# A change to a kernel

A Trainium2 kernel in Tile. Each change is traced through the code before it is run; then its result is given, and at the end why.

## The kernel

This version passes the check below.

~~~python
import math
from contextlib import ExitStack
import concourse.bass as bass
import concourse.tile as tile
from concourse import mybir
from concourse.masks import make_identity
from concourse._compat import with_exitstack
F32 = mybir.dt.float32
I32 = mybir.dt.int32
AF = mybir.ActivationFunctionType
ALU = mybir.AluOpType
AX = mybir.AxisListType
ROUND = 12582912.0
TWO_PI = 6.283185
EPS = 1e-5
@with_exitstack
def kernel_body(
    ctx: ExitStack,
    tc: tile.TileContext,
    x: bass.AP,
    proj: bass.AP,
    Wq: bass.AP,
    bq: bass.AP,
    Wk: bass.AP,
    bk: bass.AP,
    Wv: bass.AP,
    bv: bass.AP,
    Wo: bass.AP,
    bo: bass.AP,
    W1: bass.AP,
    b1: bass.AP,
    W2: bass.AP,
    b2: bass.AP,
    Wr: bass.AP,
    br: bass.AP,
    out: bass.AP,
):
    nc = tc.nc
    B, L, D = x.shape
    P = 128
    DH, M = proj.shape
    H = D // DH
    NC = L // P
    E, _, FF = W1.shape
    NF = FF // P
    NJ = 32 // DH
    NG = P // 32
    const = ctx.enter_context(tc.tile_pool(name="const", bufs=1))
    io = ctx.enter_context(tc.tile_pool(name="io", bufs=2))
    seq = ctx.enter_context(tc.tile_pool(name="seq", bufs=2))
    small = ctx.enter_context(tc.tile_pool(name="small", bufs=3))
    rpool = ctx.enter_context(tc.tile_pool(name="rpool", bufs=2))
    feat = ctx.enter_context(tc.tile_pool(name="feat", bufs=3))
    hpool = ctx.enter_context(tc.tile_pool(name="hpool", bufs=3))
    ps_p = ctx.enter_context(tc.tile_pool(name="ps_p", bufs=1, space=bass.MemoryType.PSUM))
    ps_a = ctx.enter_context(tc.tile_pool(name="ps_a", bufs=2, space=bass.MemoryType.PSUM))
    ps_f = ctx.enter_context(tc.tile_pool(name="ps_f", bufs=2, space=bass.MemoryType.PSUM))
    def mm(*args, **kwargs):
        tc.keep_in_program_order(nc.tensor.matmul(*args, **kwargs))
    def tr(*args):
        tc.keep_in_program_order(nc.tensor.transpose(*args))
    def abank(name):
        return ps_a.tile([P, 512], F32, tag="a", name=name)
    def fbank(name):
        return ps_f.tile([P, 512], F32, tag="f", name=name)
    xs = {}
    def load_x(b):
        t = io.tile([P, NC, D], F32, tag="x", name=f"x_{b}")
        nc.sync.dma_start(out=t, in_=x[b].rearrange("(p c) d -> p c d", c=NC))
        xs[b] = t
    load_x(0)
    wnat = const.tile([P, 4, D], F32, name="wnat")
    for i, w in enumerate((Wq, Wk, Wv, Wo)):
        nc.scalar.dma_start(out=wnat[:, i, :], in_=w)
    ident = const.tile([P, P], F32, name="ident")
    make_identity(nc, ident)
    magic = const.tile([P, 1], F32, name="magic")
    nc.gpsimd.memset(magic, ROUND)
    halfpi = const.tile([P, 1], F32, name="halfpi")
    nc.gpsimd.memset(halfpi, math.pi / 2)
    eps = const.tile([P, 1], F32, name="eps")
    nc.gpsimd.memset(eps, EPS)
    mask = const.tile([P, NJ], F32, name="mask")
    nc.vector.tensor_reduce(
        mask, ident.rearrange("p (g j d) -> p j g d", j=NJ, d=DH), AX.XY, ALU.add
    )
    prep = const.tile([P, M], F32, name="prep")
    for h in range(H):
        nc.sync.dma_start(out=prep[DH * h : DH * (h + 1), :], in_=proj)
    pbd = const.tile([P, NJ * M], F32, name="pbd")
    nc.vector.tensor_tensor(
        pbd.rearrange("p (j m) -> p j m", m=M),
        prep.unsqueeze(1).to_broadcast([P, NJ, M]),
        mask.unsqueeze(2).to_broadcast([P, NJ, M]),
        ALU.mult,
    )
    NB = E * NF
    brow = const.tile([NB + 2, P], F32, name="brow")
    nc.scalar.dma_start(out=brow[0:NB, :], in_=b1.rearrange("e (c f) -> (e c) f", f=P))
    nc.scalar.dma_start(out=brow[NB : NB + 1, :], in_=bq.unsqueeze(0))
    nc.scalar.dma_start(out=brow[NB + 1 : NB + 2, :], in_=bk.unsqueeze(0))
    bvb = const.tile([P, D], F32, name="bvb")
    nc.gpsimd.dma_start(out=bvb, in_=bv.partition_broadcast(P))
    bob = const.tile([P, D], F32, name="bob")
    nc.gpsimd.dma_start(out=bob, in_=bo.partition_broadcast(P))
    brb = const.tile([P, E], F32, name="brb")
    nc.gpsimd.dma_start(out=brb, in_=br.partition_broadcast(P))
    wr = const.tile([P, E], F32, name="wr")
    nc.gpsimd.dma_start(out=wr, in_=Wr)
    b2s = const.tile([E, D], F32, name="b2s")
    nc.gpsimd.dma_start(out=b2s, in_=b2)
    desc = const.tile([P, NC, E], F32, name="desc")
    for e in range(E):
        nc.gpsimd.memset(desc[:, :, e : e + 1], float(E - e))
    w1s = const.tile([P, E, FF], F32, name="w1s")
    w2s = const.tile([P, E, NF, D], F32, name="w2s")
    for e in range(E):
        nc.sync.dma_start(out=w1s[:, e, :], in_=W1[e])
        nc.sync.dma_start(out=w2s[:, e, :, :], in_=W2[e].rearrange("(c p) d -> p c d", p=P))
    wps = fbank("wps")
    for i in range(4):
        tr(wps[:, ts(i)], wnat[:, i, :], ident)
    wT = const.tile([P, 4, D], F32, name="wT")
    nc.vector.tensor_copy(wT.rearrange("p i d -> p (i d)"), wps)
    bps = fbank("bps")
    tr(bps[:, 0 : NB + 2], brow, ident[: NB + 2, : NB + 2])
    bcol = const.tile([P, NB + 2], F32, name="bcol")
    nc.vector.tensor_copy(bcol, bps[:, 0 : NB + 2])
    def transposed(src, name, tag):
        ps = fbank(name + "_ps")
        for c in range(NC):
            tr(ps[:, ts(c)], src[:, c, :], ident)
        t = seq.tile([P, NC * P], F32, tag=tag, name=name)
        nc.vector.tensor_copy(t, ps)
        return t
    def front(p, name):
        pf = p.rearrange("p g n -> p (g n)")
        f = feat.tile([P, 2, NG * 512], F32, tag="f", name="f" + name)
        r = rpool.tile([P, NG * 512], F32, tag="r", name="r" + name)
        nc.scalar.activation(r, pf, AF.Identity, bias=magic, scale=1.0)
        nc.vector.scalar_tensor_tensor(r, r, ROUND, pf, ALU.subtract, ALU.subtract)
        nc.vector.tensor_scalar(
            f[:, 1, :].bitcast(I32), r.bitcast(I32), 0x7FFFFFFF, None, ALU.bitwise_and
        )
        return r, f
    def back(r, f):
        nc.scalar.activation(f[:, 0, :], r, AF.Sin, scale=-TWO_PI)
        nc.scalar.activation(f[:, 1, :], f[:, 1, :], AF.Sin, bias=halfpi, scale=-TWO_PI)
    def layernorm(z, dst):
        st = small.tile([P, NC, 6], F32, tag="st", name="st")
        mv = small.tile([P, NC, 2], F32, tag="mv", name="mv")
        for c in range(NC):
            nc.vector.bn_stats(st[:, c, :], z[:, c, :])
            nc.vector.bn_aggr(mv[:, c, :], st[:, c, :])
        ve = small.tile([P, NC], F32, tag="ve", name="ve")
        nc.vector.tensor_scalar(ve, mv[:, :, 1], EPS, None, ALU.add)
        sd = small.tile([P, NC], F32, tag="sd", name="sd")
        nc.scalar.activation(sd, mv[:, :, 1], AF.Sqrt, bias=eps, scale=1.0)
        rs = small.tile([P, NC], F32, tag="rs", name="rs")
        nc.vector.reciprocal(rs, sd)
        nw = small.tile([P, NC], F32, tag="nw", name="nw")
        nc.vector.tensor_tensor(nw, rs, rs, ALU.mult)
        nc.vector.tensor_tensor(nw, nw, ve, ALU.mult)
        nc.vector.tensor_scalar(nw, nw, -0.5, 1.5, ALU.mult, ALU.add)
        nc.vector.tensor_tensor(rs, rs, nw, ALU.mult)
        for c in range(NC):
            nc.vector.tensor_scalar(
                dst[:, c, :], z[:, c, :], mv[:, c, 0:1], rs[:, c : c + 1], ALU.subtract, ALU.mult
            )
    def route(yT, b):
        lps = fbank(f"lps_{b}")
        for c in range(NC):
            mm(
                lps[:, E * c : E * (c + 1)], yT[:, ts(c)], wr, start=True, stop=True
            )
        shape = [P, NC, E]
        def wide(a):
            return a.unsqueeze(2).to_broadcast(shape)
        def stile(tag):
            return small.tile(shape, F32, tag=tag, name=f"{tag}_{b}")
        def col(tag):
            return small.tile([P, NC], F32, tag=tag, name=f"{tag}_{b}")
        lg = stile("lg")
        nc.vector.tensor_tensor(
            lg,
            lps[:, 0 : NC * E].rearrange("p (c e) -> p c e", e=E),
            brb.unsqueeze(1).to_broadcast(shape),
            ALU.add,
        )
        def first_max(src, n):
            m = col(f"m{n}")
            nc.vector.tensor_reduce(m, src, AX.X, ALU.max)
            q = stile(f"q{n}")
            nc.vector.tensor_tensor(q, src, wide(m), ALU.is_equal)
            nc.vector.tensor_tensor(q, q, desc, ALU.mult)
            qm = col(f"qm{n}")
            nc.vector.tensor_reduce(qm, q, AX.X, ALU.max)
            oh = stile(f"oh{n}")
            nc.vector.tensor_tensor(oh, q, wide(qm), ALU.is_equal)
            return m, oh
        m1, oh1 = first_max(lg, 1)
        l2 = stile("l2")
        nc.vector.scalar_tensor_tensor(l2, oh1, -3e38, lg, ALU.mult, ALU.add)
        _, oh2 = first_max(l2, 2)
        ex = stile("ex")
        nc.vector.tensor_tensor(ex, lg, wide(m1), ALU.subtract)
        nc.scalar.activation(ex, ex, AF.Exp)
        nc.vector.tensor_tensor(oh1, oh1, oh2, ALU.add)
        nc.vector.tensor_tensor(ex, ex, oh1, ALU.mult)
        s = col("sum")
        nc.vector.tensor_reduce(s, ex, AX.X, ALU.add)
        rs = col("rsum")
        nc.vector.reciprocal(rs, s)
        w = seq.tile(shape, F32, tag="w", name=f"w_{b}")
        nc.vector.tensor_tensor(w, ex, wide(rs), ALU.mult)
        return w
    def prepare(b):
        xt = xs.pop(b)
        if b + 1 < B:
            load_x(b + 1)
        xT = transposed(xt, f"xT_{b}", "xT")
        scale = 1.0 / (2.0 * math.pi * math.sqrt(DH))
        qkT = []
        for i, nm in enumerate("qk"):
            ps = fbank(f"{nm}ps_{b}")
            mm(ps, wT[:, i, :], xT, start=True, stop=True)
            t = seq.tile([P, L], F32, tag=nm + "T", name=f"{nm}T_{b}")
            nc.vector.tensor_scalar(t, ps, bcol[:, NB + i : NB + i + 1], scale, ALU.add, ALU.mult)
            qkT.append(t)
        vps = fbank(f"vps_{b}")
        for c in range(NC):
            mm(vps[:, ts(c)], xT[:, ts(c)], wT[:, 2, :], start=True, stop=True)
        v = seq.tile([P, NC, D], F32, tag="v", name=f"v_{b}")
        nc.vector.tensor_tensor(
            v,
            vps.rearrange("p (c d) -> p c d", d=D),
            bvb.unsqueeze(1).to_broadcast([P, NC, D]),
            ALU.add,
        )
        xb = seq.tile([P, NC, D], F32, tag="xb", name=f"xb_{b}")
        nc.gpsimd.tensor_tensor(xb, xt, bob.unsqueeze(1).to_broadcast([P, NC, D]), ALU.add)
        return qkT[0], qkT[1], v, xb
    def keys_matmul(s, c):
        p = ps_p.tile([P, NG, 512], F32, tag="p", name=f"pk_{s.b}_{c}")
        for g in range(NG):
            r0 = 32 * g
            mm(
                p[:, g, :], s.kT[r0 : r0 + 32, ts(c)], pbd[r0 : r0 + 32, :], start=True, stop=True
            )
        return p
    def queries_matmul(s, j):
        p = ps_p.tile([P, NG, 512], F32, tag="p", name=f"pq_{s.b}_{j}")
        for g in range(NG):
            r0 = 32 * g
            mm(
                p[:, g, :], pbd[r0 : r0 + 32, ts(j)], s.qT[r0 : r0 + 32, :], start=True, stop=True
            )
        return p
    def keys_values(s, c, f):
        if c == 0:
            s.kvT = [abank(f"kvT_{s.b}_{cs}") for cs in range(2)]
        for cs in range(2):
            for g in range(NG):
                r0 = 32 * g
                mm(
                    s.kvT[cs][r0 : r0 + 32, :],
                    s.v[:, c, r0 : r0 + 32],
                    f[:, cs, 512 * g : 512 * (g + 1)],
                    start=(c == 0),
                    stop=(c == NC - 1),
                )
    def mask_kv(s):
        s.kvm = []
        for cs in range(2):
            kvm = small.tile([P, NJ, M], F32, tag="kvm", name=f"kvm_{s.b}_{cs}", bufs=2)
            nc.vector.scalar_tensor_tensor(
                kvm,
                s.kvT[cs].rearrange("p (j m) -> p j m", m=M),
                1.0 / M,
                mask.unsqueeze(2).to_broadcast([P, NJ, M]),
                ALU.mult,
                ALU.mult,
            )
            s.kvm.append(kvm)
    def transpose_kv(s):
        s.kv = seq.tile([P, 2, NJ, D], F32, tag="kv", name=f"kv_{s.b}")
        for cs in range(2):
            ps = fbank(f"kvps_{s.b}_{cs}")
            for j in range(NJ):
                tr(ps[:, ts(j)], s.kvm[cs][:, j, :], ident)
            nc.vector.tensor_copy(s.kv[:, cs, :, :].rearrange("p j d -> p (j d)"), ps)
    def queries(s, j, f):
        if j == 0:
            s.oT = abank(f"oT_{s.b}")
        for cs in range(2):
            for g in range(NG):
                r0 = 32 * g
                mm(
                    s.oT[r0 : r0 + 32, :],
                    s.kv[:, cs, j, r0 : r0 + 32],
                    f[:, cs, 512 * g : 512 * (g + 1)],
                    start=(j == 0 and cs == 0),
                    stop=(j == NJ - 1 and cs == 1),
                )
    def evict_out(s):
        s.aT = seq.tile([P, L], F32, tag="aT", name=f"aT_{s.b}")
        nc.vector.tensor_copy(s.aT, s.oT)
    def finish(b, xb, aT):
        zps = fbank(f"zps_{b}")
        for c in range(NC):
            mm(zps[:, ts(c)], aT[:, ts(c)], wT[:, 3, :], start=True, stop=True)
        z = seq.tile([P, NC, D], F32, tag="z", name=f"z_{b}")
        nc.vector.tensor_tensor(z, zps.rearrange("p (c d) -> p c d", d=D), xb, ALU.add)
        y = seq.tile([P, NC, D], F32, tag="y", name=f"y_{b}")
        layernorm(z, y)
        yield
        yT = transposed(y, f"yT_{b}", "yT")
        yield
        w = route(yT, b)
        yield
        tps = fbank(f"tps_{b}")
        for c in range(NC):
            tr(tps[0:E, ts(c)], w[:, c, :], ident)
        wTt = seq.tile([E, L], F32, tag="wTt", name=f"wTt_{b}")
        nc.vector.tensor_copy(wTt, tps[0:E, :])
        yield
        cps = fbank(f"cps_{b}")
        for c in range(NC):
            mm(cps[:, ts(c)], wTt[:, ts(c)], b2s, start=True, stop=True)
        acc = seq.tile([P, NC, D], F32, tag="acc", name=f"acc_{b}")
        nc.vector.tensor_tensor(acc, cps.rearrange("p (c d) -> p c d", d=D), y, ALU.add)
        waiting.append(experts(b, yT, w, acc))
        yield
    def experts(b, yT, w, acc):
        hTs = {}
        def hidden(e):
            hT = hTs[e] = hpool.tile([P, NF, L], F32, tag="hT", name=f"hT_{b}_{e}")
            for fc in range(NF):
                hps = fbank(f"hps_{b}_{e}_{fc}")
                mm(hps, w1s[:, e, ts(fc)], yT, start=True, stop=True)
                bias = bcol[:, e * NF + fc : e * NF + fc + 1]
                if fc % 2:
                    nc.scalar.activation(hT[:, fc, :], hps, AF.Relu, bias=bias, scale=1.0)
                else:
                    nc.vector.tensor_scalar(hT[:, fc, :], hps, bias, 0.0, ALU.add, ALU.max)
                yield
        yield from hidden(0)
        for e in range(E):
            if e + 1 < E:
                yield from hidden(e + 1)
            hT = hTs.pop(e)
            ups = fbank(f"ups_{b}_{e}")
            for c in range(NC):
                for fc in range(NF):
                    mm(
                        ups[:, ts(c)],
                        hT[:, fc, ts(c)],
                        w2s[:, e, fc, :],
                        start=(fc == 0),
                        stop=(fc == NF - 1),
                    )
                if c < NC - 1:
                    yield
            for c in range(NC):
                nc.vector.scalar_tensor_tensor(
                    acc[:, c, :], ups[:, ts(c)], w[:, c, e : e + 1], acc[:, c, :], ALU.mult, ALU.add
                )
            if e < E - 1:
                yield
        o = io.tile([P, NC, D], F32, tag="o", name=f"o_{b}")
        layernorm(acc, o)
        nc.sync.dma_start(out=out[b].rearrange("(p c) d -> p c d", c=NC), in_=o)
        yield
    waiting = []
    def expert_steps(n):
        while n and waiting:
            if next(waiting[0], waiting) is waiting:
                waiting.pop(0)
            else:
                n -= 1
    class Sequence:
        def __init__(self, b):
            self.b = b
            self.qT, self.kT, self.v, self.xb = prepare(b)
    fronts = []
    backs = []
    ending = iter(())
    def products():
        nonlocal ending
        s, kind, n, f = backs.pop(0)
        if kind == "k":
            keys_values(s, n, f)
            if n == NC - 1:
                mask_kv(s)
                expert_steps(3)
                transpose_kv(s)
        else:
            queries(s, n, f)
            if n == NJ - 1:
                evict_out(s)
                ending = finish(s.b, s.xb, s.aT)
    def sines():
        s, kind, n, r, f = fronts.pop(0)
        back(r, f)
        backs.append((s, kind, n, f))
    following = Sequence(0)
    for b in range(B):
        s = following
        for i in range(NC + NJ):
            kind, n = ("k", i) if i < NC else ("q", i - NC)
            p = keys_matmul(s, n) if kind == "k" else queries_matmul(s, n)
            r, f = front(p, f"{kind}_{b}_{n}")
            fronts.append((s, kind, n, r, f))
            if backs:
                products()
            expert_steps(4)
            if len(fronts) > 1:
                sines()
            next(ending, None)
            expert_steps(4)
            next(ending, None)
            if i == NC + 1 and b + 1 < B:
                following = Sequence(b + 1)
    while fronts or backs:
        if backs:
            products()
        if fronts:
            sines()
        expert_steps(4)
    for _ in ending:
        expert_steps(4)
    while waiting:
        expert_steps(4)
def ts(i, size=128):
    return slice(i * size, (i + 1) * size)
_INS = [
    "L0_attn_x", "L0_attn_proj_mat", "L0_attn_Wq", "L0_attn_bq", "L0_attn_Wk", "L0_attn_bk",
    "L0_attn_Wv", "L0_attn_bv", "L0_attn_Wo", "L0_attn_bo", "L0_ffn_W1", "L0_ffn_b1",
    "L0_ffn_W2", "L0_ffn_b2", "L0_ffn_Wr", "L0_ffn_br",
]
_OUTS = [((8, 512, 128), "float32")]
def kernel(**inputs):
    import numpy as _np
    import concourse.bacc as _bacc
    import concourse.tile as _tile
    from concourse import mybir as _mybir
    from concourse.bass_utils import run_bass_kernel_spmd as _run
    nc = _bacc.Bacc("TRN2", target_bir_lowering=False, num_devices=1)
    arrays, args = {}, []
    for name in _INS:
        a = _np.ascontiguousarray(inputs[name])
        arrays[f"in_{name}_dram"] = a
        args.append(nc.dram_tensor(f"in_{name}_dram", a.shape, _mybir.dt.from_np(a.dtype), kind="ExternalInput").ap())
    for i, (shape, dtype) in enumerate(_OUTS):
        dt = _mybir.dt.from_np(_np.dtype(dtype))
        args.append(nc.dram_tensor(f"out_{i}_dram", shape, dt, kind="ExternalOutput").ap())
    with _tile.TileContext(nc) as tc:
        kernel_body(tc, *args)
    r = _run(nc, [arrays], core_ids=[0])
    got = tuple(r.results[0][f"out_{i}_dram"] for i in range(len(_OUTS)))
    return got[0]
~~~

## The check

Each version is built for the chip and then run in the instruction-level simulator with its race detector on. The run must end, and the outputs must be finite and agree with the reference within bounds. A version can fail by a data race, a semaphore race, a deadlock, NaN or inf, wrong values, a read of memory that it has not written, or a refusal by the build. The simulator fills memory that was never written with NaN and refuses most reads of bytes that still belong to an earlier tile. Tile gives a tile its slot at its first write; tiles of one tag take their slots in the order in which the code first writes them, while other ready work may be reordered; a deadlock over slots is found when the kernel is built.

## Change 1, to the kernel above

~~~diff
--- before.py
+++ after.py
@@ -3,6 +3,7 @@
 import concourse.bass as bass
 import concourse.tile as tile
 from concourse import mybir
+from concourse.ap import dram_disjoint_views
 from concourse.masks import make_identity
 from concourse._compat import with_exitstack
 F32 = mybir.dt.float32
@@ -52,6 +53,10 @@
     rpool = ctx.enter_context(tc.tile_pool(name="rpool", bufs=2))
     feat = ctx.enter_context(tc.tile_pool(name="feat", bufs=3))
     hpool = ctx.enter_context(tc.tile_pool(name="hpool", bufs=3))
+    wpool = ctx.enter_context(tc.tile_pool(name="wpool", bufs=3))
+    keep = ctx.enter_context(tc.tile_pool(name="keep", bufs=4))
+    slots = ctx.enter_context(tc.tile_pool(name="slots", bufs=3))
+    groups = ctx.enter_context(tc.tile_pool(name="groups", bufs=2))
     ps_p = ctx.enter_context(tc.tile_pool(name="ps_p", bufs=1, space=bass.MemoryType.PSUM))
     ps_a = ctx.enter_context(tc.tile_pool(name="ps_a", bufs=2, space=bass.MemoryType.PSUM))
     ps_f = ctx.enter_context(tc.tile_pool(name="ps_f", bufs=2, space=bass.MemoryType.PSUM))
@@ -65,7 +70,7 @@
         return ps_f.tile([P, 512], F32, tag="f", name=name)
     xs = {}
     def load_x(b):
-        t = io.tile([P, NC, D], F32, tag="x", name=f"x_{b}")
+        t = io.tile([P, NC, D], F32, tag="x", name=f"x_{b}", bufs=3)
         nc.sync.dma_start(out=t, in_=x[b].rearrange("(p c) d -> p c d", c=NC))
         xs[b] = t
     load_x(0)
@@ -99,6 +104,8 @@
     nc.scalar.dma_start(out=brow[0:NB, :], in_=b1.rearrange("e (c f) -> (e c) f", f=P))
     nc.scalar.dma_start(out=brow[NB : NB + 1, :], in_=bq.unsqueeze(0))
     nc.scalar.dma_start(out=brow[NB + 1 : NB + 2, :], in_=bk.unsqueeze(0))
+    b1s = const.tile([E, FF], F32, name="b1s")
+    nc.scalar.dma_start(out=b1s, in_=b1)
     bvb = const.tile([P, D], F32, name="bvb")
     nc.gpsimd.dma_start(out=bvb, in_=bv.partition_broadcast(P))
     bob = const.tile([P, D], F32, name="bob")
@@ -112,11 +119,47 @@
     desc = const.tile([P, NC, E], F32, name="desc")
     for e in range(E):
         nc.gpsimd.memset(desc[:, :, e : e + 1], float(E - e))
-    w1s = const.tile([P, E, FF], F32, name="w1s")
-    w2s = const.tile([P, E, NF, D], F32, name="w2s")
+    load_x(1)
+    wcat = tc.dram_tile([E, P, FF + NF * D], F32, name="wcat")
     for e in range(E):
-        nc.sync.dma_start(out=w1s[:, e, :], in_=W1[e])
-        nc.sync.dma_start(out=w2s[:, e, :, :], in_=W2[e].rearrange("(c p) d -> p c d", p=P))
+        nc.sync.dma_start(out=wcat[e, :, 0:FF], in_=W1[e])
+        nc.sync.dma_start(
+            out=wcat[e, :, FF:].rearrange("p (c d) -> p c d", d=D),
+            in_=W2[e].rearrange("(c p) d -> p c d", p=P),
+        )
+    load_x(2)
+    gstart = [sum(GROUPS[:i]) for i in range(len(GROUPS))]
+    NT = [NC * 2 * n + E - 1 for n in GROUPS]
+    zero = const.tile([P, 4 * D], F32, name="zero")
+    nc.gpsimd.memset(zero, 0.0)
+    ys_d, os_d = [], []
+    for i, n in enumerate(NT):
+        ys_d.append(tc.dram_tile([n * P, D], F32, name=f"ys_{i}"))
+        os_d.append(tc.dram_tile([n * P, D], F32, name=f"os_{i}"))
+        for t0 in range(0, n, 4):
+            k = min(4, n - t0)
+            nc.sync.dma_start(
+                out=ys_d[i][t0 * P : (t0 + k) * P, :].rearrange("(p k) d -> p (k d)", k=k),
+                in_=zero[:, 0 : k * D],
+            )
+    ones = const.tile([P, P], F32, name="ones")
+    nc.gpsimd.memset(ones, 1.0)
+    ltri = const.tile([P, P], F32, name="ltri")
+    nc.gpsimd.affine_select(
+        ltri, ones, pattern=[[1, P]], compare_op=ALU.is_gt, fill=0.0, base=0, channel_multiplier=-1
+    )
+    upto = const.tile([P, E, E], F32, name="upto")
+    nc.gpsimd.memset(upto, 0.0)
+    for e in range(E):
+        nc.gpsimd.memset(upto[:, e, 0 : e + 1], 1.0)
+    ramp_i = const.tile([P, max(NT)], I32, name="ramp_i")
+    nc.gpsimd.iota(ramp_i, pattern=[[1, max(NT)]], base=0, channel_multiplier=0)
+    ramp = const.tile([P, max(NT)], F32, name="ramp")
+    nc.gpsimd.tensor_copy(ramp, ramp_i)
+    own_i = const.tile([P, 1], I32, name="own_i")
+    nc.gpsimd.iota(own_i, pattern=[[0, 1]], base=0, channel_multiplier=1)
+    own = const.tile([P, 1], F32, name="own")
+    nc.gpsimd.tensor_copy(own, own_i)
     wps = fbank("wps")
     for i in range(4):
         tr(wps[:, ts(i)], wnat[:, i, :], ident)
@@ -126,6 +169,37 @@
     tr(bps[:, 0 : NB + 2], brow, ident[: NB + 2, : NB + 2])
     bcol = const.tile([P, NB + 2], F32, name="bcol")
     nc.vector.tensor_copy(bcol, bps[:, 0 : NB + 2])
+    bdiag = const.tile([P, NF, E * E], F32, name="bdiag")
+    nc.gpsimd.memset(bdiag, 0.0)
+    nc.vector.tensor_copy(
+        bdiag[:, :, :: E + 1], bcol[:, 0:NB].rearrange("p (e c) -> p c e", c=NF)
+    )
+    nb1s = const.tile([E, FF], F32, name="nb1s")
+    nc.vector.tensor_scalar(nb1s, b1s, -1.0, None, ALU.mult)
+    def stage(index, name):
+        t = wpool.tile([P, FF + NF * D], F32, tag="w", name=name)
+        nc.sync.dma_start(out=t, in_=wcat[index].rearrange("o p n -> (o p) n"))
+        return t
+    shift = const.tile([E, D], F32, name="shift")
+    def shifts():
+        sps = None
+        for e in range(E):
+            wst = stage(slice(e, e + 1), f"wsh_{e}")
+            if e == 0:
+                yield
+                sps = abank("sps")
+            for c in range(NF):
+                mm(
+                    sps[0:E, 0:D],
+                    bdiag[:, c, ts(e, E)],
+                    wst[:, FF + D * c : FF + D * (c + 1)],
+                    start=(e == 0 and c == 0),
+                    stop=(e == E - 1 and c == NF - 1),
+                )
+            if e < E - 1:
+                yield
+        nc.vector.tensor_tensor(shift, sps[0:E, 0:D], b2s, ALU.add)
+        yield
     def transposed(src, name, tag):
         ps = fbank(name + "_ps")
         for c in range(NC):
@@ -195,29 +269,31 @@
             nc.vector.tensor_tensor(q, q, desc, ALU.mult)
             qm = col(f"qm{n}")
             nc.vector.tensor_reduce(qm, q, AX.X, ALU.max)
-            oh = stile(f"oh{n}")
+            oh = keep.tile(shape, F32, tag=f"oh{n}", name=f"oh{n}_{b}")
             nc.vector.tensor_tensor(oh, q, wide(qm), ALU.is_equal)
             return m, oh
         m1, oh1 = first_max(lg, 1)
         l2 = stile("l2")
         nc.vector.scalar_tensor_tensor(l2, oh1, -3e38, lg, ALU.mult, ALU.add)
-        _, oh2 = first_max(l2, 2)
-        ex = stile("ex")
-        nc.vector.tensor_tensor(ex, lg, wide(m1), ALU.subtract)
-        nc.scalar.activation(ex, ex, AF.Exp)
-        nc.vector.tensor_tensor(oh1, oh1, oh2, ALU.add)
-        nc.vector.tensor_tensor(ex, ex, oh1, ALU.mult)
+        m2, oh2 = first_max(l2, 2)
+        w = keep.tile([P, 2, NC], F32, tag="w", name=f"w_{b}")
+        d = col("d")
+        nc.vector.tensor_tensor(d, m2, m1, ALU.subtract)
+        nc.scalar.activation(d, d, AF.Exp)
         s = col("sum")
-        nc.vector.tensor_reduce(s, ex, AX.X, ALU.add)
-        rs = col("rsum")
-        nc.vector.reciprocal(rs, s)
-        w = seq.tile(shape, F32, tag="w", name=f"w_{b}")
-        nc.vector.tensor_tensor(w, ex, wide(rs), ALU.mult)
-        return w
+        nc.vector.tensor_scalar(s, d, 1.0, None, ALU.add)
+        nc.vector.reciprocal(w[:, 0, :], s)
+        nc.vector.tensor_tensor(w[:, 1, :], d, w[:, 0, :], ALU.mult)
+        wide_w = stile("ww")
+        nc.vector.tensor_tensor(wide_w, oh1, wide(w[:, 0, :]), ALU.mult)
+        ow = stile("ow")
+        nc.vector.tensor_tensor(ow, oh2, wide(w[:, 1, :]), ALU.mult)
+        nc.vector.tensor_tensor(wide_w, wide_w, ow, ALU.add)
+        return oh1, oh2, w, wide_w
     def prepare(b):
         xt = xs.pop(b)
-        if b + 1 < B:
-            load_x(b + 1)
+        if 0 < b < B - 2:
+            load_x(b + 2)
         xT = transposed(xt, f"xT_{b}", "xT")
         scale = 1.0 / (2.0 * math.pi * math.sqrt(DH))
         qkT = []
@@ -309,72 +385,213 @@
         zps = fbank(f"zps_{b}")
         for c in range(NC):
             mm(zps[:, ts(c)], aT[:, ts(c)], wT[:, 3, :], start=True, stop=True)
-        z = seq.tile([P, NC, D], F32, tag="z", name=f"z_{b}")
+        z = seq.tile([P, NC, D], F32, tag="z", name=f"z_{b}", bufs=1)
         nc.vector.tensor_tensor(z, zps.rearrange("p (c d) -> p c d", d=D), xb, ALU.add)
-        y = seq.tile([P, NC, D], F32, tag="y", name=f"y_{b}")
+        y = keep.tile([P, NC, D], F32, tag="y", name=f"y_{b}")
         layernorm(z, y)
         yield
         yT = transposed(y, f"yT_{b}", "yT")
         yield
-        w = route(yT, b)
+        oh1, oh2, w, wide_w = route(yT, b)
+        g = group_of(b)
+        chosen = small.tile([P, NC, E], F32, tag="chosen", name=f"chosen_{b}")
+        nc.gpsimd.tensor_tensor(chosen, oh1, oh2, ALU.add)
+        before = small.tile([P, NC + 1, E], F32, tag="before", name=f"before_{b}")
+        if g.members:
+            nc.gpsimd.tensor_copy(before[:, 0, :], g.members[-1].before[:, NC, :])
+        else:
+            nc.gpsimd.memset(before[:, 0, :], 0.0)
+        for c in range(NC):
+            nc.gpsimd.tensor_tensor(before[:, c + 1, :], before[:, c, :], chosen[:, c, :], ALU.add)
         yield
         tps = fbank(f"tps_{b}")
         for c in range(NC):
-            tr(tps[0:E, ts(c)], w[:, c, :], ident)
+            tr(tps[0:E, ts(c)], wide_w[:, c, :], ident)
         wTt = seq.tile([E, L], F32, tag="wTt", name=f"wTt_{b}")
         nc.vector.tensor_copy(wTt, tps[0:E, :])
         yield
         cps = fbank(f"cps_{b}")
         for c in range(NC):
-            mm(cps[:, ts(c)], wTt[:, ts(c)], b2s, start=True, stop=True)
-        acc = seq.tile([P, NC, D], F32, tag="acc", name=f"acc_{b}")
+            mm(cps[:, ts(c)], wTt[:, ts(c)], shift, start=True, stop=True)
+        acc = keep.tile([P, NC, D], F32, tag="acc", name=f"acc_{b}")
         nc.vector.tensor_tensor(acc, cps.rearrange("p (c d) -> p c d", d=D), y, ALU.add)
-        waiting.append(experts(b, yT, w, acc))
+        rps = fbank(f"rps_{b}")
+        n = NC * E
+        mm(rps[:, 0:n], ltri, chosen.rearrange("p c e -> p (c e)"), start=True, stop=False)
+        mm(
+            rps[:, 0:n], ones, before[:, 0:NC, :].rearrange("p c e -> p (c e)"),
+            start=False, stop=True,
+        )
+        mm(rps[:, n : n + E], ones, before[:, NC, :], start=True, stop=True)
+        rank = keep.tile([P, (NC + 1) * E], F32, tag="rank", name=f"rank_{b}")
+        nc.vector.tensor_copy(rank, rps[:, 0 : n + E])
+        g.members.append(Member(b, y, acc, oh1, oh2, w, rank, before))
+        if len(g.members) == GROUPS[g.i]:
+            yield
+            dispatch(g)
         yield
-    def experts(b, yT, w, acc):
-        hTs = {}
-        def hidden(e):
-            hT = hTs[e] = hpool.tile([P, NF, L], F32, tag="hT", name=f"hT_{b}_{e}")
-            for fc in range(NF):
-                hps = fbank(f"hps_{b}_{e}_{fc}")
-                mm(hps, w1s[:, e, ts(fc)], yT, start=True, stop=True)
-                bias = bcol[:, e * NF + fc : e * NF + fc + 1]
-                if fc % 2:
-                    nc.scalar.activation(hT[:, fc, :], hps, AF.Relu, bias=bias, scale=1.0)
-                else:
-                    nc.vector.tensor_scalar(hT[:, fc, :], hps, bias, 0.0, ALU.add, ALU.max)
+    class Member:
+        def __init__(self, b, y, acc, oh1, oh2, w, rank, before):
+            self.b, self.y, self.acc, self.oh1, self.oh2 = b, y, acc, oh1, oh2
+            self.w, self.rank, self.before = w, rank, before
+    class Group:
+        def __init__(self, i):
+            self.i = i
+            self.members = []
+    all_groups = [Group(i) for i in range(len(GROUPS))]
+    def group_of(b):
+        return all_groups[max(i for i, s in enumerate(gstart) if s <= b)]
+    def dispatch(g):
+        T = NT[g.i]
+        n = NC * E
+        def gtile(shape, tag, dtype=F32):
+            return groups.tile(shape, dtype, tag=tag, name=f"{tag}_{g.i}")
+        count = g.members[-1].rank[:, n : n + E]
+        tiles = gtile([P, E], "tiles")
+        nc.vector.tensor_scalar(tiles, count, 1.0 / P, 0.49609375, ALU.mult, ALU.add)
+        nc.vector.tensor_scalar(tiles, tiles, ROUND, ROUND, ALU.add, ALU.subtract)
+        run = gtile([P, E, E], "run")
+        nc.vector.tensor_tensor(run, tiles.unsqueeze(1).to_broadcast([P, E, E]), upto, ALU.mult)
+        end = gtile([P, E], "end")
+        nc.vector.tensor_reduce(end, run, AX.X, ALU.add)
+        first = gtile([P, E], "first")
+        nc.vector.tensor_tensor(first, end, tiles, ALU.subtract)
+        nc.vector.tensor_scalar(first, first, float(P), None, ALU.mult)
+        over = gtile([P, T, E], "over")
+        nc.vector.tensor_tensor(
+            over,
+            end.unsqueeze(1).to_broadcast([P, T, E]),
+            ramp[:, 0:T].unsqueeze(2).to_broadcast([P, T, E]),
+            ALU.is_le,
+        )
+        expert = gtile([P, T], "expert")
+        nc.vector.tensor_reduce(expert, over, AX.X, ALU.add)
+        nc.vector.tensor_scalar(expert, expert, float(E - 1), None, ALU.min)
+        g.expert = gtile([P, T], "expert_i", I32)
+        nc.vector.tensor_copy(g.expert, expert)
+        sel = gtile([E, T], "sel")
+        nc.vector.tensor_scalar(sel, expert[0:E, :], own[0:E, :], None, ALU.is_equal)
+        nps = fbank(f"nps_{g.i}")
+        for c in range(NF):
+            mm(nps[:, T * c : T * (c + 1)], nb1s[:, ts(c)], sel, start=True, stop=True)
+        g.nb1 = gtile([P, T, NF], "nb1")
+        nc.vector.tensor_copy(
+            g.nb1, nps[:, 0 : NF * T].rearrange("p (c t) -> p t c", t=T)
+        )
+        views = dram_disjoint_views(ys_d[g.i], 2 * NC * len(g.members))
+        for m in g.members:
+            place = small.tile([P, NC, E], F32, tag="place", name=f"place_{m.b}")
+            nc.vector.tensor_tensor(
+                place,
+                m.rank[:, 0:n].rearrange("p (c e) -> p c e", e=E),
+                first.unsqueeze(1).to_broadcast([P, NC, E]),
+                ALU.add,
+            )
+            slot = small.tile([P, 2, NC], F32, tag="slot", name=f"slot_{m.b}")
+            for k, oh in enumerate((m.oh1, m.oh2)):
+                own_place = small.tile([P, NC, E], F32, tag="own_place", name=f"op_{m.b}_{k}")
+                nc.vector.tensor_tensor(own_place, place, oh, ALU.mult)
+                nc.vector.tensor_reduce(slot[:, k, :], own_place, AX.X, ALU.add)
+            m.slot = keep.tile([P, 2, NC], I32, tag="slot_i", name=f"slot_i_{m.b}")
+            nc.vector.tensor_copy(m.slot, slot)
+            for k in range(2):
+                for c in range(NC):
+                    nc.gpsimd.indirect_dma_start(
+                        views.pop(),
+                        bass.IndirectOffsetOnAxis(ap=m.slot[:, k, c : c + 1], axis=0),
+                        m.y[:, c, :],
+                        None,
+                    )
+        g.work = experts(g)
+        waiting.append(g)
+    def experts(g):
+        T = NT[g.i]
+        ys, os = ys_d[g.i], os_d[g.i]
+        pend = None
+        yg = yTg = og = None
+        def answer(pend):
+            nonlocal og
+            t, hT, wst, bank = pend
+            for c in range(NF):
+                mm(
+                    bank[:, 0:D],
+                    hT[:, c, :],
+                    wst[:, FF + D * c : FF + D * (c + 1)],
+                    start=(c == 0),
+                    stop=(c == NF - 1),
+                )
+            t0 = t - t % 4
+            k = min(4, T - t0)
+            if t == t0:
+                og = slots.tile([P, 4, D], F32, tag="og", name=f"og_{g.i}_{t}")
+            nc.scalar.activation(og[:, t - t0, :], bank[:, 0:D], AF.Identity)
+            if t == t0 + k - 1:
+                nc.sync.dma_start(
+                    out=os[t0 * P : (t0 + k) * P, :].rearrange("(k p) d -> p k d", p=P),
+                    in_=og[:, 0:k, :],
+                )
+        for t in range(T):
+            if t % 4 == 0:
+                k = min(4, T - t)
+                yg = slots.tile([P, 4, D], F32, tag="yg", name=f"yg_{g.i}_{t}", bufs=2)
+                nc.sync.dma_start(
+                    out=yg[:, 0:k, :],
+                    in_=ys[t * P : (t + k) * P, :].rearrange("(k p) d -> p k d", p=P),
+                )
+                tps = fbank(f"gps_{g.i}_{t}")
+                for i in range(k):
+                    tr(tps[:, ts(i)], yg[:, i, :], ident)
+                yTg = slots.tile([P, 4 * P], F32, tag="yTg", name=f"yTg_{g.i}_{t}")
+                nc.vector.tensor_copy(yTg[:, 0 : k * P], tps[:, 0 : k * P])
+            e = nc.values_load(
+                g.expert[0:1, t : t + 1],
+                engines=[mybir.EngineType.SP],
+                min_val=0,
+                max_val=E - 1,
+                skip_runtime_bounds_check_because="a count of experts, at most E - 1 by the minimum",
+            )
+            wst = stage(bass.ds(e, 1), f"wst_{g.i}_{t}")
+            bank = fbank(f"hps_{g.i}_{t}")
+            for c in range(NF):
+                mm(bank[:, ts(c)], wst[:, ts(c)], yTg[:, ts(t % 4)], start=True, stop=True)
+            hT = hpool.tile([P, NF, P], F32, tag="hT", name=f"hT_{g.i}_{t}")
+            nc.vector.tensor_tensor(
+                hT,
+                bank.rearrange("p (c n) -> p c n", n=P),
+                g.nb1[:, t, :].unsqueeze(2).to_broadcast([P, NF, P]),
+                ALU.max,
+            )
+            yield
+            if pend is not None:
+                answer(pend)
                 yield
-        yield from hidden(0)
-        for e in range(E):
-            if e + 1 < E:
-                yield from hidden(e + 1)
-            hT = hTs.pop(e)
-            ups = fbank(f"ups_{b}_{e}")
-            for c in range(NC):
-                for fc in range(NF):
-                    mm(
-                        ups[:, ts(c)],
-                        hT[:, fc, ts(c)],
-                        w2s[:, e, fc, :],
-                        start=(fc == 0),
-                        stop=(fc == NF - 1),
+            pend = (t, hT, wst, bank)
+        answer(pend)
+        yield
+        for m in g.members:
+            for k in range(2):
+                got = keep.tile([P, NC, D], F32, tag="got", name=f"got_{m.b}_{k}", bufs=3)
+                for c in range(NC):
+                    nc.gpsimd.indirect_dma_start(
+                        got[:, c, :],
+                        None,
+                        os,
+                        bass.IndirectOffsetOnAxis(ap=m.slot[:, k, c : c + 1], axis=0),
                     )
-                if c < NC - 1:
-                    yield
-            for c in range(NC):
-                nc.vector.scalar_tensor_tensor(
-                    acc[:, c, :], ups[:, ts(c)], w[:, c, e : e + 1], acc[:, c, :], ALU.mult, ALU.add
-                )
-            if e < E - 1:
-                yield
-        o = io.tile([P, NC, D], F32, tag="o", name=f"o_{b}")
-        layernorm(acc, o)
-        nc.sync.dma_start(out=out[b].rearrange("(p c) d -> p c d", c=NC), in_=o)
-        yield
+                for c in range(NC):
+                    nc.vector.scalar_tensor_tensor(
+                        m.acc[:, c, :], got[:, c, :], m.w[:, k, c : c + 1], m.acc[:, c, :],
+                        ALU.mult, ALU.add,
+                    )
+            o = io.tile([P, NC, D], F32, tag="o", name=f"o_{m.b}")
+            layernorm(m.acc, o)
+            nc.scalar.dma_start(out=out[m.b].rearrange("(p c) d -> p c d", c=NC), in_=o)
     waiting = []
+    clock = 0
     def expert_steps(n):
         while n and waiting:
-            if next(waiting[0], waiting) is waiting:
+            g = waiting[0]
+            if next(g.work, waiting) is waiting:
                 waiting.pop(0)
             else:
                 n -= 1
@@ -392,7 +609,7 @@
             keys_values(s, n, f)
             if n == NC - 1:
                 mask_kv(s)
-                expert_steps(3)
+                expert_steps(1)
                 transpose_kv(s)
         else:
             queries(s, n, f)
@@ -403,7 +620,25 @@
         s, kind, n, r, f = fronts.pop(0)
         back(r, f)
         backs.append((s, kind, n, f))
+    owed = 0.0
+    step = 0
+    ready = []
+    def beside():
+        nonlocal owed
+        if not waiting:
+            return
+        g = waiting[0]
+        if g.i not in started:
+            started[g.i] = step
+        if step < started[g.i] + LAG:
+            return
+        owed += NT[g.i] / (NC + NJ) / (GROUPS[g.i + 1] if g.i + 1 < len(GROUPS) else 1)
+        n = int(owed)
+        owed -= n
+        expert_steps(n)
+    started = {}
     following = Sequence(0)
+    ahead = shifts()
     for b in range(B):
         s = following
         for i in range(NC + NJ):
@@ -413,14 +648,18 @@
             fronts.append((s, kind, n, r, f))
             if backs:
                 products()
-            expert_steps(4)
+            beside()
             if len(fronts) > 1:
                 sines()
             next(ending, None)
-            expert_steps(4)
+            beside()
             next(ending, None)
+            if b == 0 and i >= NC + 2:
+                for _ in range(5):
+                    next(ahead, None)
             if i == NC + 1 and b + 1 < B:
                 following = Sequence(b + 1)
+            step += 1
     while fronts or backs:
         if backs:
             products()
@@ -431,6 +670,8 @@
         expert_steps(4)
     while waiting:
         expert_steps(4)
+GROUPS = (2, 2, 2, 1, 1)
+LAG = 4
 def ts(i, size=128):
     return slice(i * size, (i + 1) * size)
 _INS = [
~~~

### Trace

1. The hunks, in order.
 - Import of `dram_disjoint_views`; four new SBUF pools: `wpool` (3), `keep` (4), `slots` (3), `groups` (2).
 - `x` gets `bufs=3`; `load_x(1)` and `load_x(2)` move up front, and `prepare` loads `b + 2`.
 - `w1s`/`w2s` go; a DRAM tile `wcat`, zeroed DRAM `ys_i`, DRAM `os_i` and constants (`ltri`, `upto`, `ramp`, `own`, `bdiag`, `nb1s`) come in.
 - `shifts()` accumulates `sps` in an `abank`.
 - `route` returns one-hots and two weights; `finish` computes ranks and calls `dispatch`.
 - `dispatch` computes slots and scatters `y`; `experts(g)` runs token tiles, holding `bank = fbank(...)` over yields; a gather follows.
 - `beside()` paces the expert steps; `GROUPS = (2, 2, 2, 1, 1)`, `LAG = 4`.

2. Shapes. `pbd[..., ts(j)]` and a 512-column `p` give M=128, NJ=4, DH=8. `bank.rearrange("p (c n) -> p c n", n=P)` into `[P, NF, P]` gives NF=4, FF=512. E is not printed; E=8 is used below, with NT = 4*2*2+7 = 23 for a group of two. PSUM: `ps_p` 4 banks, `ps_a` 2, `ps_f` 2, which is all 8.

3. Is there SBUF space? In bytes: const 18912, io 10240, seq 43008, small about 9472, rpool 16384, feat 49152, hpool 6144, wpool 12288, keep 24448, slots 16384, groups 3520. The sum is 209952, about 205.0 KiB, against the roughly 208 KiB that the Trainium skill's SBUF page leaves after the descriptor scratch. It fits, with about 3 KiB to spare.

4. Loads of x. `x_0..x_2` up front; `0 < b < B - 2` loads 3..7 at b=1..5. `x_3` takes the slot of `x_0`, whose readers are in `prepare(0)`. Every `xs.pop(b)` finds its tile.

5. Algebra of the bias: max(h, -b1) = relu(h+b1) - b1, so b1·W2 + b2 must be added per expert. `bdiag[:, :, :: E + 1]` puts `bcol` column e*NF+c at column e of block e, so `sps` row e is b1[e]·W2[e], and `shift` adds `b2s`. Consistent.

6. Does `sps` starve `ps_a`? At b=0, i=5 `mask_kv` reads both `kvT` banks; at i=6 `oT_0` takes one and `sps` the other. Ten `next(ahead)` calls at i=6 and i=7 cover the first yield, e=0..7 and the `shift` add. `sps` is free before `kvT_1` at b=1, i=2. `shift` is written before its first use in `finish(0)` at b=1. Closed.

7. When does the first group start? `finish(1)` begins at b=2, i=1: segments 1 and 2 there, 3 and 4 at i=2, 5 and `dispatch(g0)` at i=3. At b=2, i=4 `beside` sets `started[0] = 20`; with LAG it acts from step 24, which is b=3, i=0. Each call adds 23/8/2 = 1.4375. `expert_steps(1)` in `products()` obeys no lag: at b=2, i=5 it runs expert step 1.

8. What does each step leave held in `ps_f`? Step 1 is t=0: `gps` is evicted to `yTg`, `hps_0` written. `pend = (t, hT, wst, bank)` keeps the bank, since `answer` later writes `bank[:, 0:D]`. Step 2 is t=1: `hps_1` written, `hps_0` still unanswered, then `yield`. Step 3 is `answer(0)`, whose `activation` into `og` is the last read of `hps_0`. So an even step 2t ends with `hps_{t-1}` and `hps_t` both live: both slots of `ps_f`. An odd step ends with one live. The code before the change held at most `ups` over a yield, leaving one bank.

9. Is any `fbank` first written after an even step and before the next odd one? All matmuls and transposes pass through `tc.keep_in_program_order`, so such a write would stand ahead of the `answer` that frees the bank. Pacing by hand at b=3:
 - i=0, first `beside`: owed 1.4375, one step: step 2, both banks held. `next(ending)` is idle, because `finish(1)` has ended.
 - i=0, second `beside`: owed 1.875, one step: step 3, `answer(0)`; one bank held.
 - i=1: `products()` evicts `oT_2` and sets `ending = finish(2)`. First `beside`: owed 2.3125, two steps: step 4 (t=2) and step 5 (`answer(1)`). One bank held, `hps_2`. `next(ending)` runs segment 1; `zps_2` takes the free bank and is read out into `z`.
 - i=1, second `beside`: owed 1.75, one step: step 6, t=3. `hps_3` takes the second bank; `hps_2` waits for `answer(2)`, which is step 7.
 - i=1, second `next(ending)`: segment 2, `yT = transposed(y, f"yT_{b}", "yT")`, which does `ps = fbank(name + "_ps")` and four `tr`.

10. Can the `yT_2` transposes get a slot? One must come from `hps_2` or `hps_3`. `hps_2` is released after the matmuls and activation of `answer(2)`, issued at i=2, after these transposes in TensorE program order. `hps_3` needs `answer(3)`, later still. The transposes wait for a slot, and the matmuls that free it wait behind the transposes. Other engines may be reordered, but the TensorE chain is fixed, so no reordering breaks the cycle.

11. Does this hang on E=8? With E=4, NT=19 and the rate is 1.1875: steps 2 and 3 at i=0, then step 4 alone at the first `beside` of i=1, and `zps_2` meets two held banks. With E=16, rate 1.9375: step 2, then 3 and 4, then 5 and 6, and `zps_2` is again blocked. The cycle appears for each of these E.

12. Remaining places, briefly. `acc_4` and `w_4` need `acc_0` and `w_0`, released by the gather of g0, emitted at b=4, i=7, before `finish(4)` at b=5. `w_6` needs the g1 gather, which falls in the first `beside` of b=7, i=2, just ahead of `route(6)`. The `before` tiles are read one member later with three buffers. `ys_i` is zero-filled before the scatters, so rows of no token read zeros. GpSimd additions touch SBUF only, which respects the PSUM rule. The body of `dram_disjoint_views` is not printed.

13. Weighing: the pacing close calls of step 12 close, and space fits narrowly. The certain fault is the PSUM slot cycle: two `hps` banks held over a yield in a pool of two, with `yT_2_ps` put between them and `answer(2)` by program order. It depends on no timing and arises while slots are allotted, before any value is computed. The forecast is a deadlock over `ps_f` slots, found at the build.

Verdict before the run: it deadlocks (chance of passing: 6 in 100).

### Result

The version deadlocked.

~~~text
DeadlockException: Deadlock detected!
Tile yg_0_12_1798 (needed by I-1799, InstDMACopy from kernel.py::537) is waiting for a slot of tag 'yg' of pool 'slots' (bufs=2); all of that tag's slots are held by yg_0_4_1426, yg_0_8_1637.
Tile x_7_2345 (needed by I-2346, InstDMACopy from kernel.py::74) is waiting for a slot of tag 'x' of pool 'io' (bufs=3); all of that tag's slots are held by x_4_772, x_5_1205, x_6_1697.
Tile wst_0_5_1531 (needed by I-1532, InstDMACopy from kernel.py::181) is waiting for a slot of tag 'w' of pool 'wpool' (bufs=3); all of that tag's slots are held by wst_0_2_1333, wst_0_3_1385, wst_0_4_1438.
Tile xb_5_2369 (needed by I-2370, InstTensorTensor from kernel.py::317) is waiting for a slot of tag 'xb' of pool 'seq' (bufs=2); all of that tag's slots are held by xb_3_1229, xb_4_1721.
Tile yT_2_ps_1394 (needed by I-1395, InstMatmult from kernel.py::66) is waiting for a slot of tag 'f' of pool 'ps_f' (bufs=2); all of that tag's slots are held by hps_0_2_1335, hps_0_3_1387.
If the tiles on a line above must be live at the same time, raise bufs= for their tag or give some of them another tag.
  line 698, in kernel: with _tile.TileContext(nc) as tc:
~~~

## Trying a fix

Steps 8 to 10 found it: the message has yT_2_ps waiting for tag 'f' of ps_f, bufs=2, held by hps_0_2 and hps_0_3. A repair must stop pend from keeping a bank over a yield; a bank taken inside answer needs no further PSUM.

~~~diff
--- before.py
+++ after.py
@@ -512,5 +512,6 @@
         def answer(pend):
             nonlocal og
-            t, hT, wst, bank = pend
+            t, hT, wst = pend
+            bank = fbank(f"ups_{g.i}_{t}")
             for c in range(NF):
                 mm(
@@ -566,5 +567,5 @@
                 answer(pend)
                 yield
-            pend = (t, hT, wst, bank)
+            pend = (t, hT, wst)
         answer(pend)
         yield
~~~

Each hps bank is now last read by the maximum into hT, and each ups bank by the activation in the same step, so no expert bank is needed beyond its step. Steps and their count stay, and SBUF does not grow. The risk lies in later reuse: nb1_4 may be written before group 2 ends and holds nps_4 meanwhile, but the other bank still lets group 2 advance. The scatters' views are not printed. Passing is likely. Chance of passing: 77 in 100.

The patched version passed the check.

The run confirms the reading of step 8: with `pend` holding no bank, the build completes and the outputs agree; the version was not run on a chip. The patch cures the fault. It gives up the reuse of a hidden bank for the answer, so each `answer` takes a slot of its own. "must stop pend from keeping a bank over a yield" is too strong, since one bank may stay if `answer` frees it before `experts` takes its next `fbank`. In the try's "may be written before group 2 ends", that copy waits for group 2's old `nb1` slot, whose last reader is the last maximum of group 2.

## Why change 1 failed

A PSUM tile holds its slot until its last use. When the open tiles of a tag fill `bufs`, no later tile of that tag may come ahead, in the program order of TensorE, of the matmuls that lead to a release. The rule comes from the message and from `tc.keep_in_program_order`. Before the change each hidden bank was read out before the yield, so `ups` alone stayed open and one slot was free.

On a chip. The build stops while the instructions are being ordered, so no program exists and nothing reaches a chip.

The trace in hindsight. The forecast was right. Steps 8 to 10 decided it; the pacing of step 9, 1.4375 per call, recounts to step 6 just before the `yT_2` transposes.

One wording in step 12 does not hold if it means all the work that the change adds on GpSimd: "GpSimd additions touch SBUF only". The new `nc.gpsimd.indirect_dma_start` calls also write views of `ys_d[g.i]` and read `os`, both DRAM; none touches PSUM.

Steps 3, 6, 7, 9 and 12 rest on E=8, which is not printed; step 11 covers E=4 and E=16, and those were not run. The space sum recounts to 209952 bytes. The failing run settles the slot cycle alone. The patched version keeps the ranks, the bias algebra and the gathers as the change wrote them, and it passed the check with them. No second fault showed.

To carry over. When a generator keeps a PSUM tile open across a yield, count the tiles of that tag live at each yield. If they fill `bufs`, look for another taker emitted before the release on an engine held in program order.
